# A change to a kernel

A Trainium2 kernel in Tile for eight cores. Each change is traced through the code before it is run; then its result is given, and at the end why.

## The inputs

From the reference program:

~~~python
kernel_name = 'mk_flamingo_gated_d1_seqx_r8_d6c229'
~~~

The reference program's inputs, by name, type and shape, before any split over the cores:

~~~text
x: bfloat16 [4, 256, 256]
ctx_2048: bfloat16 [4, 256, 256]
g_xattn: bfloat16 [1]
g_ffn: bfloat16 [1]
L0_ffn_gate_w: bfloat16 [8, 256]
L0_ffn_shared_gate_w: bfloat16 [1, 256]
L0_ffn_wg: bfloat16 [8, 176, 256]
L0_ffn_wu: bfloat16 [8, 176, 256]
L0_ffn_wd: bfloat16 [8, 256, 176]
L0_ffn_swg: bfloat16 [704, 256]
L0_ffn_swu: bfloat16 [704, 256]
L0_ffn_swd: bfloat16 [256, 704]
~~~

## The kernel

This version passes the check below.

~~~python
import concourse.tile as tile
from concourse import mybir
from concourse.masks import make_identity
from concourse.replica_groups import get_cc_xor_peer_info
A = mybir.AluOpType
F = mybir.ActivationFunctionType
X = mybir.AxisListType.X
BF = mybir.dt.bfloat16
FP = mybir.dt.float32
U16 = mybir.dt.uint16
U32 = mybir.dt.uint32
I32 = mybir.dt.int32
ET = mybir.EngineType
H = 256
I = 176
E = 8
NR = E * I
NH = 2112
NS = NH - NR
TOP = 1.5 * 2.0 ** 43
MAGIC = 24576.0
def input_shard_spec():
    return {
        "x": (("core_a", "core_b"), "hbm", None),
        "ctx_2048": (("core_a", "core_b"), None, None),
        "L0_ffn_wg": (("core_a", "core_b", "hbm"), None, None),
        "L0_ffn_wu": (("core_a", "core_b", "hbm"), None, None),
        "L0_ffn_wd": (None, ("core_a", "core_b", "hbm"), None),
        "L0_ffn_swd": (("core_a", "core_b", "hbm"), None),
    }
def kernel(tc, ins, outs):
    nc = tc.nc
    v, s, g, te, sp = nc.vector, nc.scalar, nc.gpsimd, nc.tensor, nc.sync
    with tc.sbuf_pool(name="sb", bufs=1) as p, tc.sbuf_pool(name="wk", bufs=2) as wk, \
            tc.psum_pool(name="ps", bufs=1) as pp, tc.psum_pool(name="ps2", bufs=2) as pp2, \
            tc.psum_pool(name="ps3", bufs=2) as pp3, \
            tc.manual_schedule(engines={ET.PE, ET.DVE, ET.Activation, ET.Pool, ET.SP}):
        xin = p.tile([128, H], BF, name="xin")
        cin = p.tile([128, 2, H], BF, name="cin")
        gg = p.tile([128, 2], BF, name="gg")
        gw = p.tile([16, H], BF, name="gw")
        SLOTS = {"A": (0, 3), "B": (3, 5)}
        wn = {(n, c): p.tile([128, b - a, H], BF, name="w%s%s" % (n, c)) for n in "gu" for c, (a, b) in SLOTS.items()}
        rem = p.tile([128, H], BF, name="rem")
        ow = p.tile([88, 2, 2, H], BF, name="ow")
        mw = p.tile([128, 2, 2, I], BF, name="mw")
        wR = p.tile([128, E, 4 * I], BF, name="wR")
        od = p.tile([32, NH], BF, name="od")
        md = p.tile([128, 17, 32], BF, name="md")
        wD = p.tile([128, 8, 17 * 32], BF, name="wD")
        every = p.tile([128, 7, H], BF, name="every")
        zero = p.tile([128, 512], BF, name="zero")
        ident = p.tile([128, 128], BF, name="ident")
        mhalf = p.tile([128, 1], FP, name="mhalf")
        ones = p.tile([4, 128], BF, name="ones")
        v.memset(zero[:], 0.0)
        v.memset(ones[:], 1.0)
        v.memset(mhalf[:], -0.5)
        v.memset(md[64:128, 16], 0.0)
        v.memset(every[:], 0.0)
        sp.dma_start(out=cin[:], in_=ins["ctx_2048"][:].flatten_outer_dims().rearrange("(n p) k -> p n k", p=128))
        s.dma_start(out=xin[:], in_=ins["x"][:].flatten_outer_dims())
        make_identity(nc, ident[:])
        g.dma_start(out=rem[0:64, :], in_=ins["L0_ffn_swg"][640:704, :])
        g.dma_start(out=rem[64:128, :], in_=ins["L0_ffn_swu"][640:704, :])
        g.dma_start(out=od[:, 0:NR].rearrange("h (e i) -> h e i", e=E), in_=ins["L0_ffn_wd"][:].rearrange("e h i -> h e i"))
        g.dma_start(out=od[:, NR:NH], in_=ins["L0_ffn_swd"][:])
        for i, n in enumerate("gu"):
            sp.dma_start(out=ow[:, i], in_=ins["L0_ffn_w" + n][:].flatten_outer_dims().rearrange("(a p) k -> p a k", p=88))
        for c, (a, b) in SLOTS.items():
            for n in "gu":
                sp.dma_start(out=wn[n, c][:], in_=ins["L0_ffn_sw" + n][0:640, :].rearrange("(p a) k -> p a k", a=5)[:, a:b])
        sp.dma_start(out=gg[:, 1:2], in_=ins["g_ffn"][:].partition_broadcast(128))
        with tc.collective(replica_groups=[list(range(8))], shared_outs=[wR[:], wD[:], every[:]], sems=3) as cc:
            def heat(n, w=512):
                for _ in range(n):
                    hot = pp2.tile([128, 512], FP, name="hot", tag="u", bufs=3)
                    te.matmul(hot[:, 0:w], zero[:, 0:128], zero[:, 0:w], start=True, stop=True)
            def copy32(eng, o, i):
                if eng is s:
                    s.copy(o.bitcast(FP), i.bitcast(FP))
                else:
                    v.tensor_copy(o.bitcast(U32), i.bitcast(U32))
            WN = {(n, c): 128 * (b - a) for n in "gu" for c, (a, b) in SLOTS.items()}
            WN["g", "B"] = 384
            wT = {k: p.tile([128, 2, w], BF, name="wT%s%s" % k) for k, w in WN.items()}
            def gu_pe(n, c):
                tp = pp3.tile([128, 2, 384], BF, name="tp", tag="wt")
                w = WN[n, c]
                for j in range(w // 128):
                    src = wn[n, c][:, j] if j < SLOTS[c][1] - SLOTS[c][0] else rem[:]
                    for k in range(2):
                        te.transpose(tp[:, k, j * 128:j * 128 + 128], src[:, k * 128:k * 128 + 128], ident[:])
                return tp
            def gu_cp(n, c, tp, eng=None):
                copy32(eng or s, wT[n, c][:], tp[:, :, 0:WN[n, c]])
            def gu_do(n, c, eng=None):
                gu_cp(n, c, gu_pe(n, c), eng)
            warm = p.tile([128, 1], FP, name="warm")
            s.activation(warm[:], mhalf[:], F.Silu)
            s.dma_start(out=gg[:, 0:1], in_=ins["g_xattn"][:].partition_broadcast(128))
            s.dma_start(out=gw[0:8, :], in_=ins["L0_ffn_gate_w"][:])
            s.dma_start(out=gw[8:9, :], in_=ins["L0_ffn_shared_gate_w"][:])
            heat(4)
            heat(1, 128)
            cTp = pp2.tile([128, 2, 256], BF, name="cTp", tag="g")
            for n in range(2):
                for k in range(2):
                    te.transpose(cTp[:, k, n * 128:n * 128 + 128], cin[:, n, k * 128:k * 128 + 128], ident[:])
            am4 = p.tile([128, 4], BF, name="am4")
            v.tensor_reduce(am4[:], cin[:].rearrange("p n (k c) -> p (n k) c", k=2), axis=X, op=A.max, apply_absolute_value=True)
            st = p.tile([128, 6], FP, name="st")
            mv = p.tile([128, 2], FP, name="mv")
            v.bn_stats(st[:], xin[:])
            heat(1, 128)
            amT = pp.tile([128, 128], BF, name="amT", tag="o")
            te.transpose(amT[0:4, :], am4[:], ident[:])
            v.bn_aggr(mv[:], st[:])
            ve = p.tile([128, 1], FP, name="ve")
            g.tensor_scalar(ve[:], in0=mv[:, 1:2], scalar1=1e-5, scalar2=None, op0=A.add)
            rstd = p.tile([128, 1], FP, name="rstd")
            g.tensor_tensor(rstd[:], in0=ve[:], in1=mhalf[:], op=A.pow)
            r4 = p.tile([128, 1], FP, name="r4")
            g.tensor_scalar(r4[:], in0=rstd[:], scalar1=448.0 / 1e-4, scalar2=None, op0=A.mult)
            d = p.tile([128, 2, 128], FP, name="d")
            amx = p.tile([4, 1], FP, name="amx")
            v.tensor_reduce(amx[:], amT[0:4, :], axis=X, op=A.max)
            v.tensor_scalar(d[:], in0=xin[:].rearrange("p (k c) -> p k c", k=2), scalar1=mv[:, 0:1], scalar2=None, op0=A.subtract)
            dg = p.tile([4, 4], BF, name="dg")
            v.tensor_scalar(dg[:], in0=ident[0:4, 0:4], scalar1=amx[:], scalar2=None, op0=A.mult)
            am = p.tile([128, 2], FP, name="am")
            v.tensor_reduce(am[:], d[:], axis=X, op=A.max, apply_absolute_value=True)
            heat(1, 256)
            tp_o = pp3.tile([128, 2, 2, I], BF, name="tp_o", tag="wt")
            for i in range(2):
                for a in range(2):
                    for k in range(2):
                        te.transpose(tp_o[:, k, i, a * 88:a * 88 + 88], ow[:, i, a, k * 128:k * 128 + 128], ident[0:88, 0:88])
            copy32(s, mw[:], tp_o[:])
            def share(i, every, mine):
                inc = cc.remote_dma_broadcast_einops(every, mine, remote_sem=cc.sems[i], repeat="R p f -> S p R f")
                cc.wait_inc(cc.sems[i], inc, acquire=[every])
            share(0, wR[:], mw[:].rearrange("p k n i -> p (k n i)"))
            heat(1, 256)
            bc = pp.tile([128, 4], FP, name="bc", tag="o")
            te.matmul(bc[:], ones[:], dg[:], start=True, stop=True)
            tg = p.tile([128, 2], FP, name="tg")
            s.activation(tg[:, 0:1], gg[:, 0:1], F.Tanh)
            sw = p.tile([128, 4], FP, name="sw")
            rw = p.tile([128, 4], FP, name="rw")
            ra = p.tile([128, 2], FP, name="ra")
            v.tensor_scalar(sw[:], in0=bc[:], scalar1=1e-6, scalar2=1.0 / 448.0, op0=A.max, op1=A.mult)
            v.reciprocal(ra[:], am[:])
            v.reciprocal(rw[:], sw[:])
            rq = p.tile([128, 2], FP, name="rq")
            v.tensor_scalar(rq[:], in0=ra[:], scalar1=448.0, scalar2=r4[:], op0=A.mult, op1=A.min)
            cy = p.tile([128, 512], FP, name="cy")
            cq = p.tile([128, 2, 256], BF, name="cq")
            cqf = cq[:].rearrange("p k n -> p (k n)")
            for k in range(2):
                for n in range(2):
                    o = k * 256 + n * 128
                    s.mul(cy[:, o:o + 128], cTp[:, k, n * 128:n * 128 + 128], rw[:, n * 2 + k:n * 2 + k + 1])
            y = p.tile([128, 256], FP, name="y")
            q = p.tile([128, 256], BF, name="q")
            df = d[:].rearrange("p a b -> p (a b)")
            for k in range(2):
                ks = slice(k * 128, k * 128 + 128)
                v.tensor_scalar(y[:, ks], in0=df[:, ks], scalar1=rq[:, k:k + 1], scalar2=None, op0=A.mult)
            heat(3, 256)
            gu_do("g", "A")
            gu_do("u", "A")
            yi, cyi = y[:].bitcast(I32), cy[:].bitcast(I32)
            def top(t):
                v.tensor_scalar(t, in0=t, scalar1=TOP, scalar2=TOP, op0=A.add, op1=A.subtract)
            def grid(o, i):
                v.tensor_scalar(o, in0=i, scalar1=MAGIC, scalar2=MAGIC, op0=A.add, op1=A.subtract)
            top(yi)
            top(cyi[:, 0:256])
            grid(q[:], y[:])
            top(cyi[:, 256:512])
            grid(cqf[:, 0:256], cy[:, 0:256])
            grid(cqf[:, 256:512], cy[:, 256:512])
            heat(1, 128)
            qTp = pp2.tile([128, 2, 128], BF, name="qTp", tag="g")
            for k in range(2):
                te.transpose(qTp[:, k], q[:, k * 128:k * 128 + 128], ident[:])
            qT = p.tile([128, 2, 128], BF, name="qT")
            copy32(s, qT[:], qTp[:])
            tp_Bg = gu_pe("g", "B")
            tp_Bu = gu_pe("u", "B")
            gu_cp("g", "B", tp_Bg)
            safe = p.tile([128, 2], FP, name="safe")
            g.tensor_scalar(safe[:], in0=am[:], scalar1=rstd[:], scalar2=1e-4, op0=A.mult, op1=A.max)
            sg = p.tile([128, 4], FP, name="sg")
            g.tensor_scalar(sg[:], in0=sw[:], scalar1=tg[:, 0:1], scalar2=1.0 / 448.0, op0=A.mult, op1=A.mult)
            al = p.tile([128, 2, 2], FP, name="al")
            for k in range(2):
                g.tensor_scalar(al[:, :, k], in0=sg[:].rearrange("p (n k) -> p n k", n=2)[:, :, k], scalar1=safe[:, k:k + 1], scalar2=None, op0=A.mult)
            P0 = pp2.tile([128, 256], FP, name="P0", tag="u", bufs=3)
            P1 = pp2.tile([128, 256], FP, name="P1", tag="u", bufs=3)
            for k, o in enumerate((P0, P1)):
                te.matmul(o[:], qT[:, k], cq[:, k], start=True, stop=True)
            x1 = p.tile([128, H], FP, name="x1")
            t1 = p.tile([128, H], FP, name="t1")
            s1 = p.tile([128, 1], FP, name="s1")
            for n in range(2):
                ns = slice(n * 128, n * 128 + 128)
                s.mul(t1[:, ns], P0[:, ns], al[:, n, 0:1])
                v.scalar_tensor_tensor(x1[:, ns], in0=P1[:, ns], scalar=al[:, n, 1:2], in1=xin[:, ns], op0=A.mult, op1=A.add)
            v.scalar_tensor_tensor(x1[:], in0=x1[:], scalar=1.0, in1=t1[:], op0=A.mult, op1=A.add, accum_out=s1[:])
            tp_d = pp3.tile([128, 17, 32], BF, name="tp_d", tag="wt")
            for t in range(17):
                if t < 11:
                    w = od[:, t * 128:t * 128 + 128]
                elif t < 16:
                    w = od[:, NR:NR + 640].rearrange("h (q a) -> h a q", a=5)[:, t - 11]
                else:
                    w = od[:, NR + 640:NH]
                te.transpose(tp_d[0:64 if t == 16 else 128, t], w, ident[0:32, 0:32])
            gwTp = pp.tile([128, 2, 16], BF, name="gwTp", tag="o")
            for k in range(2):
                te.transpose(gwTp[:, k, 0:9], gw[0:9, k * 128:k * 128 + 128], ident[0:9, 0:9])
            gu_cp("u", "B", tp_Bu)
            copy32(s, md[:, 0:16], tp_d[:, 0:16])
            copy32(s, md[0:64, 16], tp_d[0:64, 16])
            share(1, wD[:], md[:].rearrange("p t c -> p (t c)"))
            d2 = p.tile([128, 4, 128], BF, name="d2")
            d2h = d2[:, 0:2].rearrange("p a b -> p (a b)")
            d2l = d2[:, 2:4].rearrange("p a b -> p (a b)")
            dful = p.tile([128, H], FP, name="dful")
            v.tensor_scalar(d2h, in0=x1[:], scalar1=float(H), scalar2=s1[:], op0=A.mult, op1=A.subtract)
            v.tensor_scalar(dful[:], in0=x1[:], scalar1=float(H), scalar2=s1[:], op0=A.mult, op1=A.subtract)
            sq = p.tile([128, H], BF, name="sq")
            ssq = p.tile([128, 1], FP, name="ssq")
            ve2 = p.tile([128, 1], FP, name="ve2")
            rs2 = p.tile([128, 1], FP, name="rs2")
            rs2h = p.tile([128, 1], FP, name="rs2h")
            s.activation(sq[:], x1[:], F.Square, bias=s1[:], scale=-float(H), accum_out=ssq[:])
            dTp = pp2.tile([128, 4, 128], BF, name="dTp", tag="g")
            dT = p.tile([128, 4, 128], BF, name="dT")
            for j in range(2):
                te.transpose(dTp[:, j], d2[:, j], ident[:])
            v.tensor_tensor(d2l, in0=dful[:], in1=d2h, op=A.subtract)
            g.tensor_scalar(ve2[:], in0=ssq[:], scalar1=1.0 / H, scalar2=1e-5 * H * H, op0=A.mult, op1=A.add)
            g.tensor_tensor(rs2[:], in0=ve2[:], in1=mhalf[:], op=A.pow)
            g.tensor_scalar(rs2h[:], in0=rs2[:], scalar1=0.5, scalar2=None, op0=A.mult)
            copy32(s, dT[:, 0:2], dTp[:, 0:2])
            gwT = p.tile([128, 2, 16], BF, name="gwT")
            v.tensor_scalar(gwT[:, :, 0:9], in0=gwTp[:, :, 0:9], scalar1=0.5, scalar2=None, op0=A.mult)
            def d_low():
                for j in range(2, 4):
                    te.transpose(dTp[:, j], d2[:, j], ident[:])
                copy32(v, dT[:, 2:4], dTp[:, 2:4])
            SW = {"A": 384, "B": 320, 0: 352, 1: 352, 2: 352, 3: 352}
            def gate_up(c, after=()):
                gp = pp2.tile([128, 384], FP, name="gp", tag="g")
                up = pp2.tile([128, 384], FP, name="up", tag="u", bufs=3)
                for o, n in ((gp, "g"), (up, "u")):
                    for k in range(2):
                        if c in ("A", "B"):
                            w = SW[c] if n == "g" else min(SW[c], WN[n, c])
                            te.matmul(o[:, 0:w], dT[:, k], wT[n, c][:, k, 0:w], start=(k == 0), stop=(k == 1))
                        else:
                            w0 = (2 * k + "gu".index(n)) * I
                            te.matmul(o[:, 0:2 * I].rearrange("t (e i) -> t e i", e=2), dT[:, k], wR[:, 2 * c:2 * c + 2, w0:w0 + I],
                                      start=(k == 0), stop=(k == 1))
                        for hook in [f for at, f in after if at == (n, k)]:
                            hook()
                return gp, up
            def silu(c):
                sl[c] = wk.tile([128, 384], BF, name="sl", bufs=3)
                s.activation(sl[c][:, 0:SW[c]], gu[c][0][:, 0:SW[c]], F.Silu, scale=rs2[:])
            lgp = pp.tile([128, 16], FP, name="lgp", tag="o")
            def logits():
                for j in range(4):
                    te.matmul(lgp[:, 0:9], dT[:, j], gwT[:, j % 2, 0:9], start=(j == 0), stop=(j == 3))
            gu, sl = {}, {}
            gu["A"] = gate_up("A", [(("g", 0), d_low), (("u", 0), logits)])
            silu("A")
            gu["B"] = gate_up("B")
            for k in range(2):
                te.matmul(gu["B"][1][:, 256:320], dT[:, k], wT["g", "B"][:, k, 320:384], start=(k == 0), stop=(k == 1))
            th = p.tile([128, 9], FP, name="th")
            cr = p.tile([128, E], FP, name="cr")
            cr8 = p.tile([128, 1], FP, name="cr8")
            lg = p.tile([128, 9], FP, name="lg")
            v.tensor_scalar(lg[:], in0=lgp[:, 0:9], scalar1=rs2[:], scalar2=None, op0=A.mult)
            s.activation(th[:, 8:9], lg[:, 8:9], F.Tanh)
            mx = p.tile([128, 8], FP, name="mx")
            v.max(mx[:], lg[:, 0:8])
            nb = p.tile([128, 1], FP, name="nb")
            v.tensor_scalar(nb[:], in0=mx[:, 0:1], scalar1=-1.0, scalar2=None, op0=A.mult)
            v.tensor_scalar(cr8[:], in0=th[:, 8:9], scalar1=1.0, scalar2=rs2h[:], op0=A.add, op1=A.mult)
            s.activation(th[:, 0:8], lg[:, 0:8], F.Tanh, bias=nb[:])
            silu("B")
            h = p.tile([128, 17, 128], BF, name="h")
            HT = {"A": (11, 14), "B": (14, 17), 0: (0, 2), 1: (2, 5), 2: (5, 8), 3: (8, 11)}
            hf = h[:].rearrange("t a q -> t (a q)")
            def glu_s(c):
                h0 = HT[c][0] * 128
                v.scalar_tensor_tensor(hf[:, h0:h0 + SW[c]], in0=gu[c][1][:, 0:SW[c]], scalar=cr8[:], in1=sl[c][:, 0:SW[c]],
                                       op0=A.mult, op1=A.mult)
            mk = p.tile([128, 8], FP, name="mk")
            v.tensor_scalar(mk[:], in0=lg[:, 0:8], scalar1=mx[:, 3:4], scalar2=None, op0=A.is_ge)
            glu_s("A")
            den = p.tile([128, 8], FP, name="den")
            v.tensor_scalar(den[:], in0=th[:, 0:8], scalar1=-1.0, scalar2=1.0, op0=A.mult, op1=A.add)
            ex = p.tile([128, 8], FP, name="ex")
            v.scalar_tensor_tensor(ex[:], in0=th[:, 0:8], scalar=1.0, in1=mk[:], op0=A.add, op1=A.mult)
            v.reciprocal(den[:], den[:])
            sm = p.tile([128, 1], FP, name="sm")
            v.scalar_tensor_tensor(ex[:], in0=ex[:], scalar=1.0, in1=den[:], op0=A.mult, op1=A.mult, accum_out=sm[:])
            glu_s("B")
            v.reciprocal(sm[:], sm[:])
            v.tensor_scalar(cr[:], in0=ex[:], scalar1=sm[:], scalar2=rs2[:], op0=A.mult, op1=A.mult)
            def glu(c):
                for e in (2 * c, 2 * c + 1):
                    es = slice(e % 2 * I, e % 2 * I + I)
                    v.scalar_tensor_tensor(hf[:, e * I:e * I + I], in0=gu[c][1][:, es], scalar=cr[:, e:e + 1], in1=sl[c][:, es], op0=A.mult, op1=A.mult)
            hT = {}
            def h_t(c, eng):
                hp = pp3.tile([128, 4, 128], BF, name="hp", tag="wt")
                t0, t1 = HT[c]
                for t in range(t0, t1):
                    w = 64 if t == 16 else 128
                    te.transpose(hp[0:w, t - t0], h[:, t, 0:w], ident[:])
                hT[c] = wk.tile([128, 3, 128], BF, name="hT", bufs=3)
                n = min(t1, 16) - t0
                copy32(eng, hT[c][:, 0:n], hp[:, 0:n])
                if c == "B":
                    copy32(eng, hT[c][0:64, n], hp[0:64, n])
            out_p = pp.tile([128, H], FP, name="out_p", tag="o")
            def down(c):
                t0, t1 = HT[c]
                for t in range(t0, t1):
                    w = 64 if t == 16 else 128
                    te.matmul(out_p[:].rearrange("t (r c) -> t r c", r=8), hT[c][0:w, t - t0], wD[0:w, :, t * 32:t * 32 + 32],
                              start=(t == 11), stop=(t == 10))
            gu[0] = gate_up(0)
            silu(0)
            gu[1] = gate_up(1)
            silu(1)
            h_t("A", s)
            glu(0)
            gu[2] = gate_up(2)
            silu(2)
            h_t("B", s)
            glu(1)
            down("A")
            gu[3] = gate_up(3)
            silu(3)
            s.activation(tg[:, 1:2], gg[:, 1:2], F.Tanh)
            h_t(0, s)
            glu(2)
            down("B")
            h_t(1, s)
            glu(3)
            down(0)
            h_t(2, s)
            down(1)
            h_t(3, s)
            down(2)
            down(3)
            mine = p.tile([128, H], BF, name="mine")
            v.scalar_tensor_tensor(mine[:], in0=out_p[:], scalar=tg[:, 1:2], in1=x1[:], op0=A.mult, op1=A.add)
            o_rows = outs[0].rearrange("b (g p) c -> p (b g) c", p=128)
            sp.dma_start(out=o_rows[:, 0], in_=mine[:])
            for arm in tc.SwitchCoreId([ET.Pool]):
                rank = arm.logical % 8
                if rank:
                    peer = get_cc_xor_peer_info(arm.logical, rank, node_id_4=arm.node_id_4)
                    cc.remote_dma(every[:, rank - 1], mine[:], remote_sem=cc.sems[2], pid=peer.peer_pid,
                                  routing_id=peer.peer_routing_id, dma_engine_mask=peer.peer_dma_mask)
                else:
                    engines = [get_cc_xor_peer_info(arm.logical + r, r, node_id_4=arm.node_id_4).peer_dma_mask.bit_count() for r in range(1, 8)]
                    cc.wait_inc(cc.sems[2], sum(engines), acquire=[every[:]])
            sp.dma_start(out=o_rows[:, 1:8], in_=every[:])
~~~

## The check

Each version is built for the chip and then run in the instruction-level simulator with its race detector on. The run must end, and the outputs must be finite and agree with the reference within bounds. A version can fail by a data race, a semaphore race, a deadlock, NaN or inf, wrong values, a read of memory that it has not written, or a refusal by the build. The simulator fills memory that was never written with NaN and refuses most reads of bytes that still belong to an earlier tile. Tile gives a tile its slot at its first write; tiles of one tag take their slots in the order in which the code first writes them, while other ready work may be reordered; a deadlock over slots is found when the kernel is built. The race detector takes semaphore waits and drains, with what follows from them, as order. Queue order serves between TensorE's matmuls and transposes, except in the row-tile case below; on another engine it does not order a compute instruction's write after an earlier compute instruction's read, whatever the distance. It also counts as data races, when nothing orders them, two engines on one PSUM bank and 32-partition quadrant, reads included; two matmuls from different row tiles of one tiling mode into one bank and quadrant; and two Pool instructions in which different Q7 cores both read or both write the same 16 partitions, the cores being counted from each operand's start partition. A wait on an engine's compute instruction covers its earlier compute instructions. Most reads of SBUF or PSUM bytes last written under another tensor's name are refused, padding included.

## Change 1, to the kernel above

~~~diff
--- before.py
+++ after.py
@@ -48,16 +48,20 @@
         od = p.tile([32, NH], BF, name="od")
         md = p.tile([128, 17, 32], BF, name="md")
         wD = p.tile([128, 8, 17 * 32], BF, name="wD")
+        h = p.tile([128, 17, 128], BF, name="h")
         every = p.tile([128, 7, H], BF, name="every")
         zero = p.tile([128, 512], BF, name="zero")
         ident = p.tile([128, 128], BF, name="ident")
         mhalf = p.tile([128, 1], FP, name="mhalf")
+        phalf = p.tile([128, 1], FP, name="phalf")
         ones = p.tile([4, 128], BF, name="ones")
         v.memset(zero[:], 0.0)
         v.memset(ones[:], 1.0)
         v.memset(mhalf[:], -0.5)
+        v.memset(phalf[:], 0.5)
         v.memset(md[64:128, 16], 0.0)
         v.memset(every[:], 0.0)
+        v.memset(h[:, 16, 64:128], 0.0)
         sp.dma_start(out=cin[:], in_=ins["ctx_2048"][:].flatten_outer_dims().rearrange("(n p) k -> p n k", p=128))
         s.dma_start(out=xin[:], in_=ins["x"][:].flatten_outer_dims())
         make_identity(nc, ident[:])
@@ -117,19 +121,21 @@
             te.transpose(amT[0:4, :], am4[:], ident[:])
             v.bn_aggr(mv[:], st[:])
             ve = p.tile([128, 1], FP, name="ve")
-            g.tensor_scalar(ve[:], in0=mv[:, 1:2], scalar1=1e-5, scalar2=None, op0=A.add)
+            g.tensor_scalar(ve[:], in0=mv[:, 1:2], scalar1=1e-5, scalar2=1e-8, op0=A.add, op1=A.mult)
+            sd = p.tile([128, 1], FP, name="sd")
+            g.tensor_tensor(sd[:], in0=ve[:], in1=phalf[:], op=A.pow)
             rstd = p.tile([128, 1], FP, name="rstd")
             g.tensor_tensor(rstd[:], in0=ve[:], in1=mhalf[:], op=A.pow)
-            r4 = p.tile([128, 1], FP, name="r4")
-            g.tensor_scalar(r4[:], in0=rstd[:], scalar1=448.0 / 1e-4, scalar2=None, op0=A.mult)
             d = p.tile([128, 2, 128], FP, name="d")
             amx = p.tile([4, 1], FP, name="amx")
             v.tensor_reduce(amx[:], amT[0:4, :], axis=X, op=A.max)
-            v.tensor_scalar(d[:], in0=xin[:].rearrange("p (k c) -> p k c", k=2), scalar1=mv[:, 0:1], scalar2=None, op0=A.subtract)
+            s.activation(d[:].rearrange("p k c -> p (k c)"), xin[:], F.Identity, bias=mv[:, 0:1], scale=-1.0)
             dg = p.tile([4, 4], BF, name="dg")
             v.tensor_scalar(dg[:], in0=ident[0:4, 0:4], scalar1=amx[:], scalar2=None, op0=A.mult)
             am = p.tile([128, 2], FP, name="am")
             v.tensor_reduce(am[:], d[:], axis=X, op=A.max, apply_absolute_value=True)
+            bc = pp.tile([128, 4], FP, name="bc", tag="o")
+            te.matmul(bc[:], ones[:], dg[:], start=True, stop=True)
             heat(1, 256)
             tp_o = pp3.tile([128, 2, 2, I], BF, name="tp_o", tag="wt")
             for i in range(2):
@@ -142,18 +148,15 @@
                 cc.wait_inc(cc.sems[i], inc, acquire=[every])
             share(0, wR[:], mw[:].rearrange("p k n i -> p (k n i)"))
             heat(1, 256)
-            bc = pp.tile([128, 4], FP, name="bc", tag="o")
-            te.matmul(bc[:], ones[:], dg[:], start=True, stop=True)
             tg = p.tile([128, 2], FP, name="tg")
-            s.activation(tg[:, 0:1], gg[:, 0:1], F.Tanh)
             sw = p.tile([128, 4], FP, name="sw")
             rw = p.tile([128, 4], FP, name="rw")
-            ra = p.tile([128, 2], FP, name="ra")
+            sf = p.tile([128, 2], FP, name="sf")
+            rq = p.tile([128, 2], FP, name="rq")
             v.tensor_scalar(sw[:], in0=bc[:], scalar1=1e-6, scalar2=1.0 / 448.0, op0=A.max, op1=A.mult)
-            v.reciprocal(ra[:], am[:])
+            v.tensor_scalar(sf[:], in0=am[:], scalar1=sd[:], scalar2=-1.0 / 448.0, op0=A.max, op1=A.mult)
             v.reciprocal(rw[:], sw[:])
-            rq = p.tile([128, 2], FP, name="rq")
-            v.tensor_scalar(rq[:], in0=ra[:], scalar1=448.0, scalar2=r4[:], op0=A.mult, op1=A.min)
+            v.reciprocal(rq[:], sf[:])
             cy = p.tile([128, 512], FP, name="cy")
             cq = p.tile([128, 2, 256], BF, name="cq")
             cqf = cq[:].rearrange("p k n -> p (k n)")
@@ -161,6 +164,7 @@
                 for n in range(2):
                     o = k * 256 + n * 128
                     s.mul(cy[:, o:o + 128], cTp[:, k, n * 128:n * 128 + 128], rw[:, n * 2 + k:n * 2 + k + 1])
+            s.activation(tg[:, 0:1], gg[:, 0:1], F.Tanh)
             y = p.tile([128, 256], FP, name="y")
             q = p.tile([128, 256], BF, name="q")
             df = d[:].rearrange("p a b -> p (a b)")
@@ -191,9 +195,9 @@
             tp_Bu = gu_pe("u", "B")
             gu_cp("g", "B", tp_Bg)
             safe = p.tile([128, 2], FP, name="safe")
-            g.tensor_scalar(safe[:], in0=am[:], scalar1=rstd[:], scalar2=1e-4, op0=A.mult, op1=A.max)
+            g.tensor_scalar(safe[:], in0=sf[:], scalar1=rstd[:], scalar2=-1e-4, op0=A.mult, op1=A.mult)
             sg = p.tile([128, 4], FP, name="sg")
-            g.tensor_scalar(sg[:], in0=sw[:], scalar1=tg[:, 0:1], scalar2=1.0 / 448.0, op0=A.mult, op1=A.mult)
+            g.tensor_scalar(sg[:], in0=sw[:], scalar1=tg[:, 0:1], scalar2=None, op0=A.mult)
             al = p.tile([128, 2, 2], FP, name="al")
             for k in range(2):
                 g.tensor_scalar(al[:, :, k], in0=sg[:].rearrange("p (n k) -> p n k", n=2)[:, :, k], scalar1=safe[:, k:k + 1], scalar2=None, op0=A.mult)
@@ -201,14 +205,17 @@
             P1 = pp2.tile([128, 256], FP, name="P1", tag="u", bufs=3)
             for k, o in enumerate((P0, P1)):
                 te.matmul(o[:], qT[:, k], cq[:, k], start=True, stop=True)
-            x1 = p.tile([128, H], FP, name="x1")
+            xa = p.tile([128, H], FP, name="xa")
             t1 = p.tile([128, H], FP, name="t1")
-            s1 = p.tile([128, 1], FP, name="s1")
+            sa = p.tile([128, 4], FP, name="sa")
+            sam = p.tile([128, 4], FP, name="sam")
+            mu = p.tile([128, 1], FP, name="mu")
             for n in range(2):
                 ns = slice(n * 128, n * 128 + 128)
-                s.mul(t1[:, ns], P0[:, ns], al[:, n, 0:1])
-                v.scalar_tensor_tensor(x1[:, ns], in0=P1[:, ns], scalar=al[:, n, 1:2], in1=xin[:, ns], op0=A.mult, op1=A.add)
-            v.scalar_tensor_tensor(x1[:], in0=x1[:], scalar=1.0, in1=t1[:], op0=A.mult, op1=A.add, accum_out=s1[:])
+                s.activation(t1[:, ns], P0[:, ns], F.Copy, scale=al[:, n, 0:1], accum_out=sa[:, n:n + 1])
+                v.scalar_tensor_tensor(xa[:, ns], in0=P1[:, ns], scalar=al[:, n, 1:2], in1=xin[:, ns], op0=A.mult, op1=A.add, accum_out=sa[:, 2 + n:3 + n])
+            v.tensor_scalar(sam[:], in0=sa[:], scalar1=1.0 / H, scalar2=0.0, op0=A.mult, op1=A.add, accum_out=mu[:])
+            x1 = p.tile([128, H], FP, name="x1")
             tp_d = pp3.tile([128, 17, 32], BF, name="tp_d", tag="wt")
             for t in range(17):
                 if t < 11:
@@ -229,23 +236,24 @@
             d2h = d2[:, 0:2].rearrange("p a b -> p (a b)")
             d2l = d2[:, 2:4].rearrange("p a b -> p (a b)")
             dful = p.tile([128, H], FP, name="dful")
-            v.tensor_scalar(d2h, in0=x1[:], scalar1=float(H), scalar2=s1[:], op0=A.mult, op1=A.subtract)
-            v.tensor_scalar(dful[:], in0=x1[:], scalar1=float(H), scalar2=s1[:], op0=A.mult, op1=A.subtract)
+            for o, ks in ((d2[:, 0], slice(0, 128)), (d2[:, 1], slice(128, 256)), (dful[:], slice(0, 256))):
+                v.scalar_tensor_tensor(o, in0=xa[:, ks], scalar=mu[:], in1=t1[:, ks], op0=A.subtract, op1=A.add)
             sq = p.tile([128, H], BF, name="sq")
             ssq = p.tile([128, 1], FP, name="ssq")
             ve2 = p.tile([128, 1], FP, name="ve2")
             rs2 = p.tile([128, 1], FP, name="rs2")
             rs2h = p.tile([128, 1], FP, name="rs2h")
-            s.activation(sq[:], x1[:], F.Square, bias=s1[:], scale=-float(H), accum_out=ssq[:])
             dTp = pp2.tile([128, 4, 128], BF, name="dTp", tag="g")
             dT = p.tile([128, 4, 128], BF, name="dT")
             for j in range(2):
                 te.transpose(dTp[:, j], d2[:, j], ident[:])
             v.tensor_tensor(d2l, in0=dful[:], in1=d2h, op=A.subtract)
-            g.tensor_scalar(ve2[:], in0=ssq[:], scalar1=1.0 / H, scalar2=1e-5 * H * H, op0=A.mult, op1=A.add)
+            copy32(s, dT[:, 0:2], dTp[:, 0:2])
+            s.activation(sq[:], dful[:], F.Square, accum_out=ssq[:])
+            g.tensor_scalar(ve2[:], in0=ssq[:], scalar1=1.0 / H, scalar2=1e-5, op0=A.mult, op1=A.add)
             g.tensor_tensor(rs2[:], in0=ve2[:], in1=mhalf[:], op=A.pow)
             g.tensor_scalar(rs2h[:], in0=rs2[:], scalar1=0.5, scalar2=None, op0=A.mult)
-            copy32(s, dT[:, 0:2], dTp[:, 0:2])
+            g.tensor_tensor(x1[:], in0=xa[:], in1=t1[:], op=A.add)
             gwT = p.tile([128, 2, 16], BF, name="gwT")
             v.tensor_scalar(gwT[:, :, 0:9], in0=gwTp[:, :, 0:9], scalar1=0.5, scalar2=None, op0=A.mult)
             def d_low():
@@ -294,7 +302,6 @@
             v.tensor_scalar(cr8[:], in0=th[:, 8:9], scalar1=1.0, scalar2=rs2h[:], op0=A.add, op1=A.mult)
             s.activation(th[:, 0:8], lg[:, 0:8], F.Tanh, bias=nb[:])
             silu("B")
-            h = p.tile([128, 17, 128], BF, name="h")
             HT = {"A": (11, 14), "B": (14, 17), 0: (0, 2), 1: (2, 5), 2: (5, 8), 3: (8, 11)}
             hf = h[:].rearrange("t a q -> t (a q)")
             def glu_s(c):
@@ -323,19 +330,14 @@
                 hp = pp3.tile([128, 4, 128], BF, name="hp", tag="wt")
                 t0, t1 = HT[c]
                 for t in range(t0, t1):
-                    w = 64 if t == 16 else 128
-                    te.transpose(hp[0:w, t - t0], h[:, t, 0:w], ident[:])
-                hT[c] = wk.tile([128, 3, 128], BF, name="hT", bufs=3)
-                n = min(t1, 16) - t0
-                copy32(eng, hT[c][:, 0:n], hp[:, 0:n])
-                if c == "B":
-                    copy32(eng, hT[c][0:64, n], hp[0:64, n])
+                    te.transpose(hp[:, t - t0], h[:, t], ident[:])
+                hT[c] = wk.tile([128, 3, 128], BF, name="hT", bufs=4)
+                copy32(eng, hT[c][:, 0:t1 - t0], hp[:, 0:t1 - t0])
             out_p = pp.tile([128, H], FP, name="out_p", tag="o")
             def down(c):
                 t0, t1 = HT[c]
                 for t in range(t0, t1):
-                    w = 64 if t == 16 else 128
-                    te.matmul(out_p[:].rearrange("t (r c) -> t r c", r=8), hT[c][0:w, t - t0], wD[0:w, :, t * 32:t * 32 + 32],
+                    te.matmul(out_p[:].rearrange("t (r c) -> t r c", r=8), hT[c][:, t - t0], wD[:, :, t * 32:t * 32 + 32],
                               start=(t == 11), stop=(t == 10))
             gu[0] = gate_up(0)
             silu(0)
@@ -358,8 +360,8 @@
             glu(3)
             down(0)
             h_t(2, s)
+            h_t(3, s)
             down(1)
-            h_t(3, s)
             down(2)
             down(3)
             mine = p.tile([128, H], BF, name="mine")
~~~

### Trace

1. Diff, in order:
   - `h` moves up among the early `p` tiles. New `phalf` is set to 0.5, and `h[:, 16, 64:128]` is zeroed by VectorE.
   - `ve` gains a factor 1e-8, `sd` (Pool pow 0.5) is added, and `r4` goes.
   - `d` moves to ScalarE with the opposite sign.
   - `bc` and its matmul move above one `heat`; PSUM tag "o".
   - `sf` replaces `ra`, `rq` is rewritten, and the first Tanh moves after the `cy` loop.
   - `safe` and `sg` are rescaled.
   - `xa`, `sa`, `sam`, `mu` replace the old `x1`/`s1` chain.
   - `d2`, `dful`, the Square and `ve2` lose the factor H. `x1` becomes a Pool add.
   - `h_t` and `down` use full 128 rows, and `hT` gets 4 slots.
   - `h_t(3)` moves before `down(1)`.

2. Are the bytes of `h` all written before the wide transposes? `glu` writes flat columns e*176, for e=7 ending at 8*176 = 1408 = 11*128. `glu_s("A")` writes 1408 to 1791. `glu_s("B")` starts at 14*128 = 1792 and writes 320, ending at 2111. 2112 = 16*128+64, so the remaining columns are exactly `h[:, 16, 64:128]`, which the memset covers on all 128 partitions under the name `h`. Nothing overwrites those zeros. For t=16, `te.transpose(hp[:, t - t0], h[:, t], ident[:])` gives zero rows 64 to 127.

3. Does the K=128 matmul on t=16 read unwritten weights? `wD[:, :, 512:544]` on partitions 64 to 127 comes from `md[64:128, 16]`, zeroed by `v.memset(md[64:128, 16], 0.0)` and broadcast with all of `md` in `share(1, wD[:], ...)`. Zero times zero adds nothing. The copy reads `hp[:, 0:t1 - t0]`: 3 blocks for B, all written, and 2 for chunk 0. `hT[c][:, t - t0]` stays within the copied blocks.

4. Do the `hT` and `hp` slots cycle? First writes of `hT` are A, B, 0, 1, 2, 3. Four slots hold A, B, 0, 1; 2 needs A's, freed by `down("A")`, and 3 needs B's, freed by `down("B")`. Both `down` calls stand earlier on the PE queue than `h_t(2)`, so `h_t(3)` before `down(1)` makes no cycle. `hp` has two slots in "wt": hp(3) takes hp(1)'s place, freed by a ScalarE copy that waits only on earlier transposes. `glu(3)` on VectorE precedes and needs `gate_up(3)`, `silu(3)` and `cr`, all issued. No cycle forms.

5. Does moving `bc` upset tag "o" (one slot)? Order remains `amT`, `bc`, `gwTp`, `lgp`, `out_p`. `bc` waits for `amx`, the last read of `amT`, and for `dg`. On VectorE those precede `am`, which waits for ScalarE's `d`. `d` waits on `bn_aggr`, earlier on VectorE. PE stalls on nothing behind itself. `bc`'s reader `sw` is issued before any later use of the slot.

6. Does the sign of `d` come back? The Trainium skill's ScalarE page gives ACTIVATE as func(scale*in + bias), so `d` = mean - x, in one fused rounding. `am` uses absolute values. `sd` = 1e-4*sqrt(var+1e-5), so `sf` = -max(am, sd)/448 and `rq` = -448/max(am, sd). `y = d*rq` is (x-mean)*448/max(am, sd). The old form, min(448/am, rstd*448/1e-4), is the same quantity apart from last-place rounding. With var = 0, `sd` is about 3e-7, so no reciprocal of zero occurs.

7. Are the output scales right? `rstd` is now 1e4/std. `safe` = (-max/448)*(1e4/std)*(-1e-4) = max/(448*std), so one 1/448 sits here and is dropped from `sg = sw*tg`. `al` is unchanged in value. `tg[:, 0:1]` is now written after the `cy` products but still ahead of `sg` in the code, so the dependency is recorded; ScalarE's Tanh depends only on `gg`, not on Pool.

8. Is `mu` the mean of x1? `sa[:, 0:2]` are ScalarE sums of `t1` halves; `sa[:, 2:4]` are VectorE sums of `xa` halves. The four columns are disjoint and all are written before `sam`. `v.tensor_scalar(sam..., scalar1=1.0 / H, scalar2=0.0, op0=A.mult, op1=A.add, accum_out=mu[:])` sums four values divided by 256. Whether op1 is taken as an elementwise add of 0 or as the reduction seeded with 0, the sum is the same. Accumulators are FP. P0 and P1 are separate "u" tiles, hence separate banks, so ScalarE and VectorE do not meet in a bank. Copy with a [128,1] scale is legal for ScalarE, and its accumulator output sums the fp32 results.

9. Does dropping H stay consistent? `d2` and `dful` = (xa - mu) + t1 = x1 - mean. `ve2` = ssq/256 + 1e-5 and `rs2` its inverse root. Formerly `d2` was H times larger and `rs2` H times smaller, so `lg`, `silu`, `cr` and `cr8`, all products of the two, keep their value. The loop's three writes cover d2 blocks 0 and 1 and `dful`; `d2l` follows them and fills 2 and 3. The two-SBUF-input VectorE operations all start at partition 0, so the unequal-quadrant hang does not arise.

10. Who writes `x1` before `mine`? Pool's `g.tensor_tensor(x1[:], in0=xa[:], in1=t1[:], op=A.add)`, SBUF operands only, all starting at partition 0, so each core keeps its own partitions. `xa` and `t1` are complete by then, and Pool waits on `ssq` before it; ScalarE's Square waits only on `dful` and on earlier queue work, among it the dT copy after the PE transposes. None waits on Pool's later work. No reader of `s1`, `r4` or `ra` remains.

11. Any hazard from `dTp`? The dT copy now precedes Square; `d_low` writes the other half of the same tile, in the same bank, from PE. The tile tracker serialises a same-bank pair of two engines, and both accesses are to one tile. PSUM tags and counts are untouched: 1+3+2+2 = 8 banks. SBUF grows by about 2 KiB per partition, far from full.

12. Weighing: no fault was reached. The riskiest new access is the full-width read of `h[:, 16]` and its 128-row product, closed by `v.memset(h[:, 16, 64:128], 0.0)` together with the zeroed `md[64:128, 16]`. Residual doubt lies in builder treatment of the `tensor_scalar` accumulator form and in rounding near grid edges. The forecast is a pass.

Verdict before the run: it passes the check (chance of passing: 88 in 100).

### Result

The version passed the check.

## Why change 1 passed

A near version read memory that it had not written, or went out of bounds:

~~~text
concourse.bass_interp.WorkerFailure: Worker process crashed during simulation: 1 (exit code 1), 3 (exit code 1), 4 (exit code 1), 6 (exit code 1), 8 (exit code 1)
Worker 1 raised RuntimeError: Attempt to read data for sbuf tensor ssq_348 (id: 65) accessed memory that's uninitialized
(The other workers' errors are in this exception's `raised`, and on stderr.)
~~~

From that version to this one:

~~~diff
--- before.py
+++ after.py
@@ -249,10 +249,10 @@
                 te.transpose(dTp[:, j], d2[:, j], ident[:])
             v.tensor_tensor(d2l, in0=dful[:], in1=d2h, op=A.subtract)
+            copy32(s, dT[:, 0:2], dTp[:, 0:2])
+            s.activation(sq[:], dful[:], F.Square, accum_out=ssq[:])
             g.tensor_scalar(ve2[:], in0=ssq[:], scalar1=1.0 / H, scalar2=1e-5, op0=A.mult, op1=A.add)
             g.tensor_tensor(rs2[:], in0=ve2[:], in1=mhalf[:], op=A.pow)
             g.tensor_scalar(rs2h[:], in0=rs2[:], scalar1=0.5, scalar2=None, op0=A.mult)
             g.tensor_tensor(x1[:], in0=xa[:], in1=t1[:], op=A.add)
-            copy32(s, dT[:, 0:2], dTp[:, 0:2])
-            s.activation(sq[:], dful[:], F.Square, accum_out=ssq[:])
             gwT = p.tile([128, 2, 16], BF, name="gwT")
             v.tensor_scalar(gwT[:, :, 0:9], in0=gwTp[:, :, 0:9], scalar1=0.5, scalar2=None, op0=A.mult)
~~~

The easiest place to break is the new variance chain, because the change moves Square from `x1` to `dful` and places it below the transposes and the `dT` copy. Dependencies come from the accesses traced so far, in code order, so a reader traced before its writer gets no wait on it. In this version `s.activation(sq[:], dful[:], F.Square, accum_out=ssq[:])` stands before `g.tensor_scalar(ve2[:], in0=ssq[:], ...)`, so Pool waits for ScalarE's sum.

The near version has the same two lines in the opposite order. Its message names `ssq_348` as uninitialized: `ve2` read `ssq` while no earlier traced line had written it. The only hunk between the two versions moves Square, with the `dT` copy, above `ve2`, which ties the message to that order. That a read gets no wait on a writer traced after it follows from Tile's tracking and this message.

The new full-width read, `h[:, 16]`, is kept defined by `v.memset(h[:, 16, 64:128], 0.0)`, and its product by the zeroed `md[64:128, 16]`. The scales cancel: `rstd` grows by 1e4, `safe` takes -1e-4 and carries one 1/448 through `sf`, and `sg` drops one.

On a chip. No chip run of this version is shown, and a pass in the simulator leaves that open.

The trace in hindsight. The forecast was right. Steps 2 and 3 close the widened reads and steps 6 to 9 the algebra. The place the near version broke is touched only in step 10, "Pool waits on `ssq` before it", without setting the writer's line against the reader's.
Step 11's "SBUF grows by about 2 KiB per partition" holds as a rounding: `xa` adds 1024 bytes, the fourth `hT` slot 768, and the small tiles 36 net; `h` only moves. Before padding the sum is 1828 bytes, about 1.8 KiB.
Step 1 is false in "above one `heat`": `bc` moves above both `heat(1, 256)` calls, and above the `tp_o` transposes and `share(0, ...)` between them. Step 9 is false in saying that `cr` and `cr8` are products of `d2` and `rs2` and keep their value: they carry only `rs2` or `rs2h`, so they grow by H, and it is their product with the up projection in `glu` and `glu_s` that is unchanged. Neither slip touches the forecast. The result settles the doubts over the `tensor_scalar` accumulator form and the rounding, in the simulator.

To carry over. When a rewrite moves a statistic's producer among its consumers on other engines, check that the line writing it, an `accum_out=` included, stands in the code before the first line reading it.
